# A change to a kernel

A Trainium2 kernel in raw Bass. Each change is traced through the code before it is run; then its result is given, and at the end why.

## The inputs

From the reference program:

~~~python
kernel_name = 'mk_decoder_preln_d1_seqx_r8_6795c0'
~~~

The reference program's inputs, by name, type and shape:

~~~text
x: float32 [128, 64, 128]
ctx_1024: float32 [128, 64, 128]
mask_BxS2_if1: int32 [128, 64]
L0_attn_Wq: float32 [128, 128]
L0_attn_Wk: float32 [128, 128]
L0_attn_Wv: float32 [128, 128]
L0_attn_Wo: float32 [128, 128]
L0_ffn_ln_scale: float32 [128]
L0_ffn_ln_bias: float32 [128]
L0_ffn_gate_w: float32 [8, 128]
L0_ffn_Wg: float32 [8, 128, 256]
L0_ffn_Wu: float32 [8, 128, 256]
L0_ffn_Wd: float32 [8, 256, 128]
L0_ffn_sWg: float32 [128, 256]
L0_ffn_sWu: float32 [128, 256]
L0_ffn_sWd: float32 [256, 128]
~~~

## The kernel

This version passes the check below. Parts that the changes do not touch are left out, as marked.

~~~python
import numpy as np
import concourse.bass as bass
from concourse import mybir
from contextlib import ExitStack
F32 = mybir.dt.float32
BF16 = mybir.dt.bfloat16
I32 = mybir.dt.int32
ALU = mybir.AluOpType
ACT = mybir.ActivationFunctionType
AX = mybir.AxisListType.X
P = 128
SEQS, T, D = 128, 64, 128
TOKENS = SEQS * T
H, DH = 16, 8
HALF = DH // 2
TILES = TOKENS // P
GT = 4
GROUPS = TILES // GT
GS = GT * P // T
GN = GT * P
R, C = 8, 2
E9 = DH + 1
SHARED_FROM = GROUPS + 2
BEHIND = 4
# ... lines 25 to 37 left out
LAG = 3
# ... lines 39 to 69 left out
def on(g):
    return not isinstance(g, int) or 0 <= g < GROUPS
def since(g, first):
    return not isinstance(g, int) or g >= first
def decoder_block(nc, x, ctx, mask, wq, wk, wv, wo, ln_scale, ln_bias, gate_w, wg, wu, wd, swg, swu, swd,
# ... lines 75 to 77 left out
    with ExitStack() as stack:
        def sb(name, shape, dt=F32):
            return stack.enter_context(nc.sbuf_tensor(name, shape, dt))
        banks = [stack.enter_context(nc.psum_tensor(f"bank{n}", [P, 512], F32)) for n in range(8)]
        A_S, A_O, FRONT0, B_S, B_T, B_O, FRONT1 = 0, 1, 2, (3, 4), 5, 6, 7
# ... lines 83 to 95 left out
        before = sb("before", [P, P], BF16)
# ... lines 97 to 103 left out
        a_stat = sb("a_stat", [P, GT, 6])
        a_mv = sb("a_mv", [P, GT, 2])
        a_rs = sb("a_rs", [P, GT])
        a_nm = sb("a_nm", [P, GT])
# ... lines 108 to 111 left out
        phi = sb("phi", [P, GT * 2 * D])
        qT = sb("qT", [P, 2, GN])
# ... lines 114 to 122 left out
        b_stat = sb("b_stat", [P, GT, 6])
        b_mv = sb("b_mv", [P, GT, 2])
        b_rs = sb("b_rs", [P, GT])
        b_nm = sb("b_nm", [P, GT])
        b_xn = sb("b_xn", [P, GT, D])
# ... lines 128 to 140 left out
        c_stat = sb("c_stat", [P, GT, 6])
        c_mv = sb("c_mv", [P, GT, 2])
        c_rs = sb("c_rs", [P, GT])
        c_nm = sb("c_nm", [P, GT])
# ... lines 145 to 174 left out
        s_sg = phi[:, :].rearrange("p (c n) -> p c n", c=CH)
# ... lines 176 to 184 left out
        names = """w_in x_in0 x_in1 x_in2 con_in s_in ffw_in set_z set_ps set_cp set_ps2 set_d
            a_st a_ag a_ve a_pw a_rsd a_xnd a_xnT_ps a_xnTd a_qk_ps a_qkd a_v_ps a_vd a_r2 a_r1 a_rt a_mn a_ex a_ph
            a_qT_ps a_qTd a_kT_ps a_kcd a_qb a_s a_am a_av a_dn a_rc a_yd a_yT_ps a_yTd a_o a_x1
            b_st b_ag b_ve b_pw b_rsd b_xnd b_qT_ps b_qcd b_in b_cT_ps b_cTd b_bi b_kb b_cb b_s b_mx b_mh
            b_e b_eT_ps b_eTd b_av b_rc b_yd b_x2
            c_st c_ag c_ve c_pw c_rsd c_xf c_cp c_v1 c_v2 c_ve2 c_rsd2 c_xfT_ps c_xfTd c_lg_ps c_ch c_lg c_ex c_seld
            c_ps c_posd c_hitd c_atd c_read c_idxd c_tick c_sc0 c_sc1
            t_ch t_done t_spare t_padded
            s_up s_si s_hd s_dn s_ac
            f_in0 f_in1 f_in2 f_in3 f_in4 f_in5 f_in6 f_in7 f_in8 f_xT_ps f_xTd f_up f_si f_hd f_hT_ps f_hTd f_dn f_yd f_tick f_out0 f_out1 f_out2 f_out3 f_out4 f_out5 f_out6 f_out7 f_out8
            y_ld0 y_ld1 y_ld2 y_ld3 y_ad y_sum y_st""".split()
        S = {n: stack.enter_context(nc.semaphore(n)) for n in names}
        c_sc = [S["c_sc0"], S["c_sc1"]]
        f_in = [S[f"f_in{u}"] for u in range(UNROLL)]
        f_out = [S[f"f_out{u}"] for u in range(UNROLL)]
        y_ld = [S[f"y_ld{u}"] for u in range(Y_RING)]
        block = stack.enter_context(nc.Block())
        tok = x.rearrange("(t s) k d -> (s k) t d", s=2)
        tok_out = out.rearrange("(t s) k d -> (s k) t d", s=2)
        ctx_v = ctx.rearrange("b k d -> k b d")
        ctx_p = ctx.rearrange("(t s) k d -> (s k) t d", s=2)
        mixed_v = mixed.rearrange("(o t p) d -> o p t d", o=TOP, p=P)
# ... lines 207 to 214 stand in the diff
                step(s + 1, 1)
            for s in range(last, GROUPS + BEHIND + 1):
                step(s, s % 2)
        def slot_of(g, k):
            return (g, k) if 0 <= k < GS else (g - 1, k + GS) if k < 0 else (g + 1, k - GS)
        def shared_of(s, k):
            return (s - SHARED_FROM) * GS + k if isinstance(s, int) else -1
        def routed_slots(eng, slot):
            for u in range(UNROLL):
                slot(0, u)
            with eng.Fori(1, TURNS) as t:
                for u in range(UNROLL):
                    slot(t, u)
            for u in range(LAG):
                slot(TURNS, u)
        def tile_of(t, u, back):
            t, u = (t, u - back) if u >= back else (t - 1, u - back + UNROLL)
            return None if isinstance(t, int) and not 0 <= t < TURNS else (t, u)
        def is_first(t, u):
            return isinstance(t, int) and t == 0 and u == 0
        @block.sync
        def _(sp):
# ... lines 237 to 240 left out
            sp.dma_start(b_xn[0:E, 0, :], gate_w).then_inc(S["w_in"], 16)
# ... lines 242 to 261 left out
            with sp.Fori(1, GROUPS) as j:
# ... lines 263 to 268 left out
            sp.wait_ge(S["a_s"], GS * GROUPS)
            sp.wait_ge(S["b_s"], GS * GROUPS)
# ... lines 271 to 281 left out
            for m in range(2):
                sp.wait_ge(c_sc[m], 16 * GT * TOP * (GROUPS // 2))
            def load_tile(t, u):
                at = sp.value_load(t_row[0:1, bass.ds(t * UNROLL + u, 1)], min_val=0,
                                   max_val=E * REGION + (SPARE - 1) * P)
                if since(t, 1):
# ... lines 288 to 303 left out
            for i in range(Y_RING, GROUPS):
                sp.wait_ge(S["y_sum"], i - Y_RING + 1)
                load_mixed(i, i % Y_RING)
            sp.wait_ge(S["y_st"], 16 * GROUPS)
        @block.tensor
        def _(pe):
# ... lines 310 to 313 left out
            pe.transpose(banks[1][:, 0:E], b_xn[0:E, 0, :], ident[0:E, 0:E]).then_inc(S["set_ps"], 1)
# ... lines 315 to 318 left out
            def a_norm_T(f, d):
                pe.wait_ge(S["a_xnd"], GT * f + GT)
                if on(d):
                    pe.wait_ge(S["c_lg"], d + 1)
                elif since(f, 1):
# ... lines 324 to 327 left out
            def a_project(f, h):
                if on(h):
                    pe.wait_ge(S["b_cTd"], h + 1)
                elif f >= 1:
                    pe.wait_ge(S["a_qTd"], f)
                pe.wait_ge(S["a_xnTd"], f + 1)
                for m, bank in enumerate((FRONT1, FRONT0)):
                    for t in range(2):
                        n = 2 * m + t
                        ins = pe.matmul(banks[bank][:, t * 2 * D:(t + 1) * 2 * D], a_xnT[:, n * P:(n + 1) * P],
                                        wqkvT[:, 0:2 * D], start=True, stop=True)
                    ins.then_inc(S["a_qk_ps"], 1)
            def a_project_v(f):
                pe.wait_ge(S["a_qkd"], 2 * f + 1)
                for b in range(GS):
                    for c in range(C):
                        ins = pe.matmul(banks[FRONT1][c * T:(c + 1) * T, b * T:(b + 1) * T],
# ... lines 345 to 351 stand in the diff
                elif on(h):
                    pe.wait_ge(S["a_x1"], h + 1)
                else:
                    pe.wait_ge(S["a_vd"], C * f + C)
                v = phi[:, :].rearrange("p (t a d) -> p t a d", t=GT, a=2)
# ... lines 357 to 366 stand in the diff
            def a_scores(a, k, par):
                pe.wait_ge(S["a_qb"], GS * a + k + 1)
                if k == 0:
                    pe.wait_ge(S["a_kcd"], C * a + C)
                if not (isinstance(a, int) and a == 0 and k == 0):
                    pe.wait_ge(S["a_am"], GS * a + k)
                pe.matmul(banks[A_S][:, :], Kc[:, par, k, :, :].rearrange("p c n -> p (c n)"),
                          Qblk[:, k % RING, :, :], start=True, stop=True).then_inc(S["a_s"], 1)
            def a_values_wait(a, k):
                pe.wait_ge(S["a_am"], GS * a + k + 1)
                if k == GS // 2:
                    pe.wait_ge(S["a_yd"], GT * a + 2)
                elif k == 0:
                    pe.wait_ge(S["a_vd"], C * a + C)
                    if since(a, 1):
# ... lines 382 to 395 left out
            def a_out(h, f):
# ... lines 397 to 401 left out
                for t in range(GT):
                    ins = pe.matmul(banks[FRONT1][:, t * D:(t + 1) * D], a_yT[:, t * P:(t + 1) * P], woT[:, :],
                                    start=True, stop=True)
                ins.then_inc(S["a_o"], 1)
            def b_ctx_T(h, a):
                pe.wait_ge(S["b_in"], B_LOADS * 16 * (h + 1))
                if not isinstance(h, int) or h >= 1:
                    pe.wait_ge(S["b_qcd"], C * h)
                else:
                    pe.wait_ge(S["a_qTd"], a + 1)
                for b in range(GS // 2):
                    ins = pe.transpose(banks[FRONT1][:, b * P:(b + 1) * P], ctxP[:, b, :], ident)
                ins.then_inc(S["b_cT_ps"], 1)
            def b_norm_T(h, f):
                pe.wait_ge(S["b_xnd"], GT * h + GT)
                if on(f):
                    pe.wait_ge(S["a_qTd"], f + 1)
                for t in range(GT):
                    ins = pe.transpose(banks[FRONT1][:, t * P:(t + 1) * P], b_xn[:, t, :], ident)
                ins.then_inc(S["b_qT_ps"], 1)
            def b_scores(b, k, par):
# ... lines 423 to 426 left out
                if not (isinstance(b, int) and b == 0 and k < 2):
# ... lines 428 to 434 left out
            def b_probs_T(b, k):
                pe.wait_ge(S["b_e"], GS * b + k + 1)
                if since(b, 1) or k >= 1:
# ... lines 438 to 441 left out
            def b_values_wait(b, k):
# ... lines 443 to 445 left out
                elif k == 0:
                    pe.wait_ge(S["b_cb"], 4 * b + 4)
                    if since(b, 1):
# ... lines 449 to 454 left out
            def c_norm_T(c, h, par):
                pe.wait_ge(S["c_xf"], GT * c + GT)
                if on(h):
                    pe.wait_ge(S["a_x1"], h + 1)
                for t in range(GT):
                    ins = pe.transpose(banks[FRONT1][:, t * P:(t + 1) * P], c_row[:, par, t, 0, 0:D], ident)
                ins.then_inc(S["c_xfT_ps"], 1)
            def c_logits(c, f, d):
                if on(f):
                    pe.wait_ge(S["a_kcd"], C * f + C)
                elif on(d):
                    pe.wait_ge(S["c_read"], d + 1)
                pe.wait_ge(S["c_xfTd"], 2 * c + 2)
                for t in range(GT):
                    ins = pe.matmul(banks[FRONT0][:, t * E:(t + 1) * E], c_xfT[:, t * P:(t + 1) * P], gateT[:, :],
                                    start=True, stop=True)
                ins.then_inc(S["c_lg_ps"], 1)
            def c_positions(d, h):
                pe.wait_ge(S["c_seld"], d + 1)
                if on(h):
                    pe.wait_ge(S["a_yTd"], h + 1)
                bank = banks[FRONT0]
                pe.matmul(bank[:, 0:GT * E], before[:, :], c_sel[:, :, :].rearrange("p t e -> p (t e)"),
                          start=True, stop=False, skip_group_check=True)
                for t in range(GT - 1):
                    later = GT - 1 - t
                    pe.matmul(bank[:, (t + 1) * E:GT * E], ones[:, :],
                              c_sel[:, t:t + 1, :].to_broadcast([P, later, E]), start=False, stop=False,
                              skip_group_check=True)
                for t in range(GT):
                    ins = pe.matmul(bank[:, GT * E:(GT + 1) * E], ones[:, :], c_sel[:, t, :], start=False,
                                    stop=(t == GT - 1), skip_group_check=True)
                ins.then_inc(S["c_ps"], 1)
            def s_up(i):
                if i == 0:
                    pe.wait_ge(S["s_in"], 3 * 16)
                    pe.wait_ge(S["a_yd"], GT * GROUPS)
                    pe.wait_ge(S["b_eTd"], GS * GROUPS)
# ... lines 493 to 499 left out
            def s_down(i):
# ... lines 501 to 503 left out
                else:
                    pe.wait_ge(S["b_yd"], 8 * GROUPS)
# ... lines 506 to 509 left out
                ins.then_inc(S["s_dn"], 1)
            def step(s, par):
                f, a, h, b, c, d = s + 1, s, s - 1, s - 2, s - 3, s - BEHIND
                odd = 1 - par
                for k in range(GS):
                    if k == 0 and on(h):
                        b_ctx_T(h, a)
                    if k == 0 and on(f):
                        a_norm_T(f, d)
                    if k == 1 and on(f):
                        a_project(f, h)
                    if k == 2 and on(f):
                        a_project_v(f)
                    if k == 2 and on(h):
# ... lines 524 to 537 stand in the diff
                        b_scores(b, k, par)
                    last_b, n = slot_of(b, k - 1)
                    if on(last_b):
                        b_probs_T(last_b, n)
                    next_a, m = slot_of(a, k + 1)
                    if on(next_a):
                        a_scores(next_a, m, odd if m == 0 else par)
                    if on(a):
                        a_values_wait(a, k)
                    if on(last_b):
                        b_values_wait(last_b, n)
                    for r in range(R):
                        if on(a):
                            ins_a = a_values(k, par, r)
                        if on(last_b):
                            ins_b = b_values(n, par if k else odd, r)
                    if on(a):
# ... lines 555 to 560 stand in the diff
                    if i in range(1, GROUPS + 1):
                        s_down(i - 1)
            steps(pe, step)
            pe.wait_ge(S["s_ac"], GROUPS)
            pe.wait_ge(S["ffw_in"], (2 + CH) * 16)
            pe.wait_ge(S["t_done"], 1)
            def tile_T(t, u):
                n = t * UNROLL + u
                pe.wait_ge(f_in[u], 16 * t + 16)
                if not is_first(t, u):
                    pe.wait_ge(S["f_xTd"], n)
                pe.transpose(banks[F_X][:, 0:P], f_x[:, u, 0:D], ident).then_inc(S["f_xT_ps"], 1)
            def expert_of(t, u):
                return pe.value_load(t_expert[0:1, bass.ds(t * UNROLL + u, 1)], min_val=0, max_val=E - 1)
# ... lines 575 to 595 left out
            def slot(t, u):
                last, third = tile_of(t, u, 1), tile_of(t, u, LAG)
                if u == 0 and last:
                    experts[-1] = expert_of(*last)
                if last:
                    tile_up(*last, experts[u - 1])
# ... lines 602 to 613 left out
        def _(act):
            act.wait_ge(S["set_ps"], 1)
            act.copy(wqkvT[:, :], banks[0][:, 0:3 * D]).then_inc(S["set_cp"], 1)
            act.copy(woT[:, :], banks[0][:, 3 * D:4 * D]).then_inc(S["set_cp"], 1)
            act.wait_ge(S["set_ps2"], 1)
            act.copy(gate_sum[:, :], banks[1][:, E:2 * E]).then_inc(S["set_cp"], 1)
# ... lines 620 to 622 left out
            def normalise(i, src, rs, nm, dst, s_rs, s_xn):
                act.wait_ge(s_rs, i + 1)
                for t in range(GT):
                    act.activation(dst(t), src(t), ACT.Identity, bias=nm[:, t:t + 1], scale=rs[:, t:t + 1]).then_inc(s_xn, 1)
            def x_tile(i):
                return lambda t: X[:, bass.ds(i * GT + t, 1), :].rearrange("p o d -> p (o d)")
            def a_norm(f):
                if since(f, 1):
                    act.wait_ge(S["a_xnT_ps"], f)
                normalise(f, x_tile(f), a_rs, a_nm, lambda t: a_xn[:, t, :], S["a_rsd"], S["a_xnd"])
            def a_norm_evac(f):
                act.wait_ge(S["a_xnT_ps"], f + 1)
                act.copy(a_xnT[:, :], banks[FRONT0][:, :]).then_inc(S["a_xnTd"], 1)
            def a_qk_evac(f):
                if since(f, 1):
                    act.wait_ge(S["a_ph"], f)
                for m, bank in enumerate((FRONT1, FRONT0)):
                    act.wait_ge(S["a_qk_ps"], 2 * f + m + 1)
                    act.copy(qk[:, m * GN:(m + 1) * GN], banks[bank][:, :]).then_inc(S["a_qkd"], 1)
            def a_v_evac(f, par):
                if since(f, 2):
                    act.wait_ge(S["a_av"], GS * (f - 1))
                act.wait_ge(S["a_v_ps"], f + 1)
                for c in range(C):
                    rows = slice(c * T, (c + 1) * T)
                    act.copy(Vblk[rows, par, :, :, c, 0:DH],
                             banks[FRONT1][rows, :].rearrange("p (b r e) -> p b r e", r=R, e=DH))\
                        .then_inc(S["a_vd"], 1)
            def a_exp(f):
                act.wait_ge(S["a_rt"], 2 * f + 2)
# ... lines 653 to 674 stand in the diff
                    act.wait_ge(S["b_av"], GS * (h - 1))
                src = ctxD[:, :, :].rearrange("p b (c r q e) -> p c q b r e", c=C, q=2, e=DH)
                for q in range(2):
                    act.activation(Cblk[:, par, :, :, c, q, 0:DH], src[:, c, q], ACT.Copy, scale=halves[:, q:q + 1])\
                        .then_inc(S["b_cb"], 1)
            def b_norm_evac(h, par):
                act.wait_ge(S["b_qT_ps"], h + 1)
                if since(h, 2):
                    act.wait_ge(S["b_s"], GS * (h - 1))
                for c in range(C):
                    act.copy(Qc[c * T:(c + 1) * T, par, :, c, :], halves_of(FRONT1, c)).then_inc(S["b_qcd"], 1)
            def b_exp(b, k):
                act.wait_ge(S["b_mh"], GS * b + k + 1)
                for r in range(R):
# ... lines 689 to 692 left out
            def b_probs_evac(b, k):
                act.wait_ge(S["b_eT_ps"], GS * b + k + 1)
                act.copy(ExT[:, k % 2].rearrange("p r c q -> p (r c q)"), banks[B_T][:, :]).then_inc(S["b_eTd"], 1)
            def c_norm(c, par):
                if since(c, 2):
                    act.wait_ge(c_sc[par], 16 * TOP * GT // 2 * (c - par))
                normalise(c, x_tile(c), c_rs, c_nm, lambda t: c_row[:, par, t, 0, 0:D], S["c_rsd"], S["c_xf"])
            def c_norm_evac(c, par):
                act.wait_ge(S["c_xfT_ps"], c + 1)
                if since(c, 1):
                    act.wait_ge(S["c_lg_ps"], c)
                act.copy(c_xfT[:, :], banks[FRONT1][:, :]).then_inc(S["c_xfTd"], 1)
                act.copy(xfT[:, bass.ds(c * GN, GN)], banks[FRONT1][:, :]).then_inc(S["c_xfTd"], 1)
            def c_second_row(c, par):
                act.wait_ge(S["c_xf"], GT * c + GT)
                act.copy(c_row[:, par, :, 1, 0:D], c_row[:, par, :, 0, 0:D]).then_inc(S["c_cp"], 1)
# ... lines 709 to 717 left out
            def step(s, par):
                e, f, a, h, b, c, d = s + 2, s + 1, s, s - 1, s - 2, s - 3, s - BEHIND
                odd = 1 - par
                for k in range(GS):
                    if k == 0 and on(f):
                        a_norm_evac(f)
                    if k == 1 and on(f):
                        a_qk_evac(f)
                    if k == 2 and on(f):
                        a_v_evac(f, odd)
                    if k == 2 and on(h):
                        a_out_evac(h)
                    if k == 3 and on(c):
                        c_norm(c, odd)
# ... lines 732 to 738 stand in the diff
                    if on(g):
                        b_probs_evac(g, n)
                    if k == 4 and on(c):
# ... lines 742 to 759 stand in the diff
                n = t * UNROLL + u
                act.wait_ge(S["f_xT_ps"], n + 1)
                act.copy(f_xT[:, u % 3, :], banks[F_X][:, 0:P]).then_inc(S["f_xTd"], 1)
            def tile_silu(t, u):
                act.wait_ge(S["f_up"], t * UNROLL + u + 1)
                act.activation(f_sg[:, u % 3, :], banks[F_UP[u % 3]][:, 0:INTER], ACT.Silu).then_inc(S["f_si"], 1)
            def tile_end(t, u):
                act.wait_ge(S["f_dn"], t * UNROLL + u + 1)
                act.activation(f_y[:, u, :], banks[F_O][:, 0:D], ACT.Copy, scale=f_x[:, u, D:D + 1]).then_inc(S["f_yd"], 1)
            def slot(t, u):
                for stage, back in ((tile_silu, 1), (tile_T_evac, 0), (tile_end, 3)):
                    tile = tile_of(t, u, back)
                    if tile:
                        stage(*tile)
            routed_slots(act, slot)
            for i in range(GROUPS):
# ... lines 776 to 778 left out
        def _(pool):
# ... lines 780 to 802 left out
            def rsqrt(i, rs, nm, s_ve, s_pw, s_rs):
                pool.wait_ge(s_ve, 2 * i + 2)
                pool.tensor_tensor(rs[:, :], rs[:, :], minus_half[:, :], ALU.pow).then_inc(s_pw, 1)
                pool.wait_ge(s_pw, i + 1)
                pool.tensor_tensor(nm[:, :], nm[:, :], rs[:, :], ALU.mult).then_inc(s_rs, 1)
            def c_variance(c):
                pool.wait_ge(S["c_rsd"], c + 1)
                pool.tensor_tensor(c_rs2[:, :], c_mv[:, :, 1], c_rs[:, :], ALU.mult).then_inc(S["c_v1"], 1)
                pool.wait_ge(S["c_v1"], c + 1)
                pool.tensor_tensor(c_rs2[:, :], c_rs2[:, :], c_rs[:, :], ALU.mult).then_inc(S["c_v2"], 1)
# ... lines 813 to 816 left out
            def build(dst, src, k):
                return pool.tensor_tensor(dst[:, k % RING, :, :], src[:, k * T:(k + 1) * T].rearrange("p (o n) -> p o n", o=1)
                                          .to_broadcast([P, R, T]), rows, ALU.mult)
            def a_block(g, k, par):
                if k == 0:
                    pool.wait_ge(S["a_qTd"], g + 1)
                if since(g, 1) or k >= RING:
                    pool.wait_ge(S["a_s"], GS * g + k - RING + 1)
                build(Qblk, qT[:, par, :], k).then_inc(S["a_qb"], 1)
            def b_block(g, k, par):
                if k == 0:
                    pool.wait_ge(S["b_cTd"], g + 1)
                if since(g, 1) or k >= RING:
                    pool.wait_ge(S["b_s"], GS * g + k - RING + 1)
                build(Kblk, ctxT[:, par, :], k).then_inc(S["b_kb"], 1)
            def a_rope(f):
                pool.wait_ge(S["a_qkd"], 2 * f + 2)
                if since(f, 1):
                    pool.wait_ge(S["a_kT_ps"], f)
                src = qk[:, :].rearrange("p (n s f) -> p n s f", s=2, f=HALF)
                dst = phi[:, :].rearrange("p (n s f) -> p n s f", s=2, f=HALF)
                for half in range(2):
                    pool.tensor_tensor(dst[:, :, half, :], src[:, :, 1 - half, :],
                                       sin.rearrange("p (o f) -> p o f", o=1).to_broadcast([P, GT * 2 * H, HALF]),
                                       ALU.mult).then_inc(S["a_r2"], 1)
            def c_scatter(d, par, t):
                if t == 0:
# ... lines 844 to 846 left out
                    if since(d, 1):
# ... lines 848 to 853 left out
            def step(s, par):
                e, f, a, h, b, c, d = s + 2, s + 1, s, s - 1, s - 2, s - 3, s - BEHIND
                odd = 1 - par
                for k in range(GS):
                    if k == 6 and on(h):
                        rsqrt(h, b_rs, b_nm, S["b_ve"], S["b_pw"], S["b_rsd"])
                    if k < 5 and on(a):
                        a_block(a, k + 3, par)
                    for n in {6: (0, 1), 7: (2,)}.get(k, ()):
                        if on(f):
                            a_block(f, n, odd)
                    g, n = slot_of(b, k + 3)
                    if on(g):
                        b_block(g, n, odd if n < 3 else par)
                    if k == 2 and on(f):
                        a_rope(f)
                    if k == 2 and on(c):
# ... lines 871 to 877 stand in the diff
                    if k < 2 and on(d - 1):
                        c_scatter(d - 1, odd, k + 2)
            steps(pool, step)
            def tile_scatter(t, u):
                pool.wait_ge(S["f_yd"], t * UNROLL + u + 1)
                if not is_first(t, u):
                    pool.wait_ge(S["f_tick"], t * UNROLL + u)
                carry_wait(0).then_inc(S["f_tick"], 1)
                pool.indirect_dma_start(mixed[:, :],
                                        bass.IndirectOffsetOnAxis(ap=f_x[:, u, D + 1:D + 2].bitcast(I32), axis=0),
                                        f_y[:, u, :], None, bounds_check=TOP * TOKENS - 1, oob_is_err=False)\
                    .then_inc(f_out[u], 16)
            def slot(t, u):
                tile = tile_of(t, u, LAG)
                if tile:
                    tile_scatter(*tile)
            routed_slots(pool, slot)
        @block.vector
        def _(dve):
            dve.wait_ge(S["set_z"], 1)
            dve.memset(pad[:, D + 1:D + 2].bitcast(I32), NOWHERE).then_inc(S["set_d"], 1)
            dve.wait_ge(S["con_in"], 16)
            dve.tensor_copy(before[:, :], const("before")).then_inc(S["set_d"], 1)
            dve.tensor_copy(c_base[:, :], const("region")).then_inc(S["set_d"], 1)
            dve.tensor_copy(c_place[:, :, :].rearrange("p t n -> p (t n)"), const("place")).then_inc(S["set_d"], 1)
            dve.wait_ge(S["w_in"], 7 * 16)
            dve.wait_ge(S["set_ps"], 1)
            dve.tensor_scalar(gateT[:, :], banks[1][:, 0:E], lnp[:, 0:1], None, ALU.mult).then_inc(S["set_d"], 1)
            dve.tensor_scalar(rot[:, P:P + E], banks[1][:, 0:E], lnp[:, 1:2], None, ALU.mult).then_inc(S["set_d"], 1)
            dve.wait_ge(S["set_cp"], 3)
            def statistics(i, src, stat, mv, rs, nm, s_st, s_ag, s_ve):
                for t in range(GT):
                    dve.bn_stats(stat[:, t, :], src(t)).then_inc(s_st, 1)
                dve.wait_ge(s_st, GT * i + GT)
                dve.memset(rs[:, :], LN_EPS)
                for t in range(GT):
                    dve.bn_aggr(mv[:, t, :], stat[:, t, :]).then_inc(s_ag, 1)
                dve.wait_ge(s_ag, GT * i + GT)
                dve.tensor_tensor(rs[:, :], rs[:, :], mv[:, :, 1], ALU.add).then_inc(s_ve, 1)
                dve.tensor_scalar(nm[:, :], mv[:, :, 0], -1.0, None, ALU.mult).then_inc(s_ve, 1)
            def x_tile(i):
                return lambda t: X[:, bass.ds(i * GT + t, 1), :].rearrange("p o d -> p (o d)")
            def a_statistics(f):
                dve.wait_ge(S["x_in2" if since(f, X_FIRST // GT) else "x_in1" if f else "x_in0"], 16)
                statistics(f, x_tile(f), a_stat, a_mv, a_rs, a_nm, S["a_st"], S["a_ag"], S["a_ve"])
            def a_rotate(f):
                dve.wait_ge(S["a_qkd"], 2 * f + 2)
                n = GT * 2 * H * 2
                dve.tensor_tensor(rot[:, :].rearrange("p (n f) -> p n f", f=HALF),
                                  qk[:, :].rearrange("p (n f) -> p n f", f=HALF),
                                  cos.rearrange("p (o f) -> p o f", o=1).to_broadcast([P, n, HALF]), ALU.mult)\
                    .then_inc(S["a_r1"], 1)
            def a_rotate2(f):
                dve.wait_ge(S["a_r1"], f + 1)
                dve.wait_ge(S["a_r2"], 2 * f + 2)
                for half, op in ((0, ALU.subtract), (1, ALU.add)):
                    v = rot[:, :].rearrange("p (n s f) -> p n s f", s=2, f=HALF)[:, :, half, :]
                    w = phi[:, :].rearrange("p (n s f) -> p n s f", s=2, f=HALF)[:, :, half, :]
                    dve.tensor_tensor(v, v, w, op).then_inc(S["a_rt"], 1)
            def a_feature(f):
                dve.wait_ge(S["a_ex"], f + 1)
                dve.scalar_tensor_tensor(phi[:, :], rot[:, :], 0.0, qk[:, :], ALU.max, ALU.add).then_inc(S["a_ph"], 1)
            def a_mask(a, k):
                dve.wait_ge(S["a_s"], GS * a + k + 1)
                dve.tensor_tensor(Am[:, k % 2, :].rearrange("p (r n) -> p r n", n=T),
                                  banks[A_S][:, :].rearrange("p (r n) -> p r n", n=T),
                                  causal.rearrange("p (o n) -> p o n", o=1).to_broadcast([P, R, T]), ALU.mult)\
                    .then_inc(S["a_am"], 1)
            def a_divide(g, m):
# ... lines 947 to 949 left out
                dve.wait_ge(S["a_dn"], 2 * g + m + 1)
                dve.reciprocal(a_rec[:, :, :], a_den[:, :, :]).then_inc(S["a_rc"], 1)
                dve.wait_ge(S["a_rc"], 2 * g + m + 1)
                if m == 0 and since(g, 1):
                    dve.wait_ge(S["a_yT_ps"], g)
                for t in range(2):
                    dst = a_y[:, 2 * m + t, :].rearrange("p (c r e) -> p r c e", c=C, e=DH)
                    src = num[:, t, :, 0:DH].rearrange("p (r c) e -> p r c e", c=C)
                    rec = a_rec[:, t, :].rearrange("p (r c o) -> p r c o", c=C, o=1).to_broadcast([P, R, C, DH])
                    dve.tensor_tensor(dst, src, rec, ALU.mult).then_inc(S["a_yd"], 1)
            def a_residual(h):
                dve.wait_ge(S["a_o"], h + 1)
                xs = X[:, group(h), :]
                dve.tensor_tensor(xs, xs, banks[FRONT1][:, :].rearrange("p (t d) -> p t d", t=GT), ALU.add)\
                    .then_inc(S["a_x1"], 1)
# ... lines 965 to 970 stand in the diff
                if since(h, 2):
                    dve.wait_ge(S["b_s"], GS * (h - 1))
                dve.scalar_tensor_tensor(ctxT[:, par, :], maskB[:, :], 0.0, banks[FRONT1][:, :], ALU.not_equal, ALU.mult)\
                    .then_inc(S["b_cTd"], 1)
                dve.tensor_scalar(bias_row[:, par, :], maskB[0:1, :], 0.0, MASKED, ALU.is_equal, ALU.mult)\
                    .then_inc(S["b_bi"], 1)
            def b_max(b, k):
                dve.wait_ge(S["b_s"], GS * b + k + 1)
                dve.tensor_reduce(mx[:, k, :], banks[B_S[k % 2]][:, :].rearrange("p (r n) -> p r n", n=T), AX, ALU.max)\
                    .then_inc(S["b_mx"], 1)
                dve.wait_ge(S["b_mx"], GS * b + k + 1)
                dve.tensor_scalar(shift[:, k, :], mx[:, k, :], -SCALE, None, ALU.mult).then_inc(S["b_mh"], 1)
            def b_divide(g, m):
                dve.wait_ge(S["b_av"], GS * g + (m + 1) * (GS // 2))
                num = banks[B_O][:, 0:2 * H * E9].rearrange("p (t n e) -> p t n e", t=2, e=E9)
                dve.reciprocal(b_rec[:, :, :], num[:, :, :, DH]).then_inc(S["b_rc"], 1)
                dve.wait_ge(S["b_rc"], 2 * g + m + 1)
                for t in range(2):
                    for c in range(C):
                        dst = b_y[:, t, :].rearrange("p (c r q e) -> p c r q e", c=C, q=2, e=DH)[:, c]
                        src = num[:, t, :, 0:DH].rearrange("p (r c q) e -> p c r q e", c=C, q=2)[:, c]
                        rec = b_rec[:, t, :].rearrange("p (r c q o) -> p c r q o", c=C, q=2, o=1)[:, c]\
                            .to_broadcast([P, R // 2, 2, DH])
                        ins = dve.tensor_tensor(dst, src, rec, ALU.mult)
                        ins.then_inc(S["b_yd"], 1)
                dve.wait_ge(S["b_yd"], 8 * g + 4 * m + 4)
                xs = X[:, bass.ds(g * GT + 2 * m, 2), :]
                dve.tensor_tensor(xs, xs, b_y[:, :, :], ALU.add).then_inc(S["b_x2"], 1)
                if m == 1:
                    dve.wait_ge(S["b_x2"], 2 * g + 2)
            def c_statistics(c):
                statistics(c, x_tile(c), c_stat, c_mv, c_rs, c_nm, S["c_st"], S["c_ag"], S["c_ve"])
            def per_token(v):
                return v.rearrange("p (t o) -> p t o", o=1).to_broadcast([P, GT, E])
            def per_expert(v):
                return v.rearrange("p (o e) -> p o e", o=1).to_broadcast([P, GT, E])
            def c_chain(c):
                def chain(ins, n):
                    ins.then_inc(S["c_ch"], 1)
                    dve.wait_ge(S["c_ch"], C_STEPS * c + n)
                return chain
            hit = c_hit[:, 0, :, :]
            def c_softmax(c):
                chain = c_chain(c)
                dve.wait_ge(S["c_rsd2"], c + 1)
                dve.wait_ge(S["c_lg_ps"], c + 1)
                logits = banks[FRONT0][:, 0:GT * E].rearrange("p (t e) -> p t e", e=E)
                chain(dve.tensor_tensor(c_p[:, :, :], logits, per_token(c_rs2[:, :]), ALU.mult), 1)
                chain(dve.tensor_tensor(c_p[:, :, :], c_p[:, :, :], per_expert(gate_sum[:, :]), ALU.add), 2)
                chain(dve.tensor_reduce(c_m[:, :], c_p[:, :, :], AX, ALU.max), 3)
                dve.tensor_tensor(c_p[:, :, :], c_p[:, :, :], per_token(c_m[:, :]), ALU.subtract).then_inc(S["c_lg"], 1)
            def c_best_of(c, n, chain, at):
                chain(dve.tensor_reduce(c_best[:, n, :], c_t[:, :, :], AX, ALU.max), at)
                chain(dve.tensor_tensor(hit, c_t[:, :, :], per_token(c_best[:, n, :]), ALU.is_equal), at + 1)
                chain(dve.tensor_tensor(hit, hit, per_expert(order), ALU.mult), at + 2)
                chain(dve.tensor_reduce(c_m[:, :], hit, AX, ALU.max), at + 3)
                chain(dve.tensor_tensor(c_pick[:, n, :, :], per_expert(order), per_token(c_m[:, :]), ALU.is_equal), at + 4)
            def c_probabilities(d):
# ... lines 1029 to 1032 left out
                chain(dve.tensor_tensor(c_t[:, :, :], c_p[:, :, :], per_token(c_m[:, :]), ALU.mult), 6)
            def c_first(d):
                chain = c_chain(d)
                c_best_of(d, 0, chain, 7)
                chain(dve.scalar_tensor_tensor(c_t[:, :, :], c_pick[:, 0, :, :], -2.0, c_t[:, :, :], ALU.mult, ALU.add), 12)
# ... lines 1038 to 1040 left out
            def c_weights(d, par):
                chain = c_chain(d)
                chain(dve.scalar_tensor_tensor(c_m[:, :], c_best[:, 0, :], TOP_EPS, c_best[:, 1, :], ALU.add, ALU.add), 18)
                chain(dve.reciprocal(c_m[:, :], c_m[:, :]), 19)
                dve.tensor_tensor(c_row[:, par, :, :, D].rearrange("p t n -> p n t"), c_best[:, :, :],
                                  c_m[:, :].rearrange("p (o t) -> p o t", o=1).to_broadcast([P, TOP, GT]), ALU.mult)
                chain(dve.tensor_copy(c_row[:, par, :, :, D + 1:ROW].bitcast(I32).rearrange("p t n o -> p t (n o)"),
                                      c_place[:, :, :]), 20)
                chain(dve.tensor_scalar(c_place[:, :, :], c_place[:, :, :], float(GN), None, ALU.add), C_STEPS)
            def c_index(d, par):
# ... lines 1051 to 1056 left out
                dve.tensor_tensor(c_hit[:, :, :, :], c_pick[:, :, :, :],
                                  c_pos[:, :, :].rearrange("p (o t) e -> p o t e", o=1).to_broadcast([P, TOP, GT, E]),
                                  ALU.mult).then_inc(S["c_hitd"], 1)
# ... lines 1060 to 1064 left out
            def table():
# ... lines 1066 to 1070 left out
                dve.wait_ge(S["c_read"], GROUPS)
# ... lines 1072 to 1074 left out
                link(dve.tensor_tensor(t_cnt[:, :], c_base[0:1, :], const("region")[0:1, :], ALU.subtract))
# ... lines 1076 to 1079 left out
                link(dve.tensor_tensor(t_sq[:, :, :], const("upto")[0:1, :].rearrange("p (a b) -> p a b", b=E),
                                       nt.to_broadcast([1, E, E]), ALU.mult))
# ... lines 1082 to 1085 left out
                link(dve.tensor_tensor(t_ge[:, :, :], t_ge[:, :, :], nt.to_broadcast(by_tile), ALU.mult))
                link(dve.tensor_reduce(t_st[:, :], t_ge[:, :, :], AX, ALU.add))
                link(dve.tensor_tensor(t_st[:, :], tile_n, t_st[:, :], ALU.subtract))
                link(dve.tensor_scalar(t_st[:, :], t_st[:, :], float(P), None, ALU.mult))
                link(dve.scalar_tensor_tensor(t_row[:, :], t_e[:, :], float(REGION), t_st[:, :], ALU.mult, ALU.add))
                dve.tensor_scalar(t_expert[:, :], t_e[:, :], float(E - 1), None, ALU.min).then_inc(S["t_done"], 1)
            def s_hidden(i):
                for c in range(CH):
                    dve.wait_ge(S["s_si"], i * CH + c + 1)
                    dve.tensor_tensor(s_h[:, i % 2, c, :], s_sg[:, c, :], banks[S_UP[c][1]][:, :], ALU.mult)\
# ... lines 1096 to 1101 left out
            def step(s, par):
                e, f, a, h, b, c, d = s + 2, s + 1, s, s - 1, s - 2, s - 3, s - BEHIND
                odd = 1 - par
                for k in range(GS):
# ... lines 1106 to 1120 left out
                    if i in range(GROUPS):
                        s_hidden(i)
                    if i in range(1, GROUPS + 1):
                        s_add(i - 1)
                    if k == 0 and on(h):
                        b_context(h, odd)
                    if k == 0 and on(d):
                        c_probabilities(d)
                    if k == 1 and on(c):
                        c_statistics(c)
                    if k == 2 and on(f):
                        a_rotate(f)
                    if k == 2 and on(d):
                        c_first(d)
                    if k == 3 and on(h):
                        a_residual(h)
                    if k == 3 and on(f):
                        a_rotate2(f)
# ... lines 1139 to 1153 stand in the diff
            def hidden(t, u):
                dve.wait_ge(S["f_si"], t * UNROLL + u + 1)
                dve.tensor_tensor(f_h[:, u % 3, :], f_sg[:, u % 3, :], banks[F_UP[u % 3]][:, INTER:2 * INTER],
                                  ALU.mult).then_inc(S["f_hd"], 1)
            def hidden_evac(t, u):
                dve.wait_ge(S["f_hT_ps"], t * UNROLL + u + 1)
                dve.tensor_copy(f_hT[:, u % 3, :], banks[F_HT[u % 3]][:, 0:INTER]).then_inc(S["f_hTd"], 1)
            def slot(t, u):
                for stage, back in ((hidden, 1), (hidden_evac, 2)):
                    tile = tile_of(t, u, back)
                    if tile:
                        stage(*tile)
            routed_slots(dve, slot)
            for i in range(GROUPS):
# ... lines 1168 to 1194 left out
~~~

## The check

Each version is built for the chip and then run in the instruction-level simulator with its race detector on. The run must end, and the outputs must be finite and agree with the reference within bounds. A version can fail by a data race, a semaphore race, a deadlock, NaN or inf, wrong values, a read of memory that it has not written, or a refusal by the build. The simulator fills memory that was never written with NaN and refuses most reads of bytes that still belong to an earlier tile.

## Change 1, to the kernel above

~~~diff
--- before.py
+++ after.py
@@ -207,8 +207,8 @@
         def group(i):
             return bass.ds(i * GT, GT)
         def steps(eng, step):
-            first, last = BEHIND + 2, GROUPS - 2
-            for s in range(-2, first):
+            first, last = BEHIND + 2, GROUPS - BEHIND
+            for s in range(-3, first):
                 step(s, s % 2)
             with eng.Fori(first, last - 1, 2) as s:
                 step(s, 0)
@@ -345,7 +345,7 @@
                                         a_xnT[:, b * T:(b + 1) * T],
                                         wqkvT[:, 2 * D + c * T:2 * D + (c + 1) * T], start=True, stop=True)
                 ins.then_inc(S["a_v_ps"], 1)
-            def a_qk_T(f, h, c, d):
+            def a_q_T(f, h, c):
                 pe.wait_ge(S["a_ph"], f + 1)
                 if on(c):
                     pe.wait_ge(S["c_xfTd"], 2 * c + 2)
@@ -357,10 +357,12 @@
                 for t in range(GT):
                     ins = pe.transpose(banks[FRONT1][:, t * P:(t + 1) * P], v[:, t, 0, :], ident)
                 ins.then_inc(S["a_qT_ps"], 1)
+            def a_k_T(f, h, d):
                 if on(d):
                     pe.wait_ge(S["c_read"], d + 1)
                 elif on(h):
                     pe.wait_ge(S["a_yTd"], h + 1)
+                v = phi[:, :].rearrange("p (t a d) -> p t a d", t=GT, a=2)
                 for t in range(GT):
                     ins = pe.transpose(banks[FRONT0][:, t * P:(t + 1) * P], v[:, t, 1, :], ident)
                 ins.then_inc(S["a_kT_ps"], 1)
@@ -524,14 +526,10 @@
                         a_out_T(h, f, d)
                     if k == 3 and on(h):
                         a_out(h, f)
-                    if k == 4 and on(d):
-                        c_positions(d, h)
                     if k == 4 and on(c):
                         c_norm_T(c, h, odd)
                     if k == 5 and on(f):
-                        a_qk_T(f, h, c, d)
-                    if k == 6 and on(c):
-                        c_logits(c, f, d)
+                        a_q_T(f, h, c)
                     if k == 7 and on(h):
                         b_norm_T(h, f)
                     if on(b):
@@ -555,6 +553,12 @@
                         ins_a.then_inc(S["a_av"], 1)
                     if on(last_b):
                         ins_b.then_inc(S["b_av"], 1)
+                    if k == 4 and on(d):
+                        c_positions(d, h)
+                    if k == 5 and on(f):
+                        a_k_T(f, h, d)
+                    if k == 6 and on(c):
+                        c_logits(c, f, d)
                     i = shared_of(s, k)
                     if i in range(GROUPS):
                         s_up(i)
@@ -653,22 +657,20 @@
                 act.activation(qk[:, :], rot[:, :], ACT.Relu, scale=-1.0).then_inc(S["a_mn"], 1)
                 act.wait_ge(S["a_mn"], f + 1)
                 act.activation(qk[:, :], qk[:, :], ACT.Exp, scale=-1.0).then_inc(S["a_ex"], 1)
-            def a_qk_T_evac(f, par):
+            def a_q_T_evac(f, par):
                 act.wait_ge(S["a_qT_ps"], f + 1)
                 if since(f, 2):
                     act.wait_ge(S["a_qb"], GS * (f - 1))
+                act.copy(qT[:, par, :], banks[FRONT1][:, :]).then_inc(S["a_qTd"], 1)
+            def a_k_T_evac(f, par):
+                act.wait_ge(S["a_kT_ps"], f + 1)
+                if since(f, 2):
                     act.wait_ge(S["a_s"], GS * (f - 1))
-                act.copy(qT[:, par, :], banks[FRONT1][:, :]).then_inc(S["a_qTd"], 1)
-                act.wait_ge(S["a_kT_ps"], f + 1)
                 for c in range(C):
                     act.copy(Kc[c * T:(c + 1) * T, par, :, c, :], halves_of(FRONT0, c)).then_inc(S["a_kcd"], 1)
             def a_out_evac(h):
                 act.wait_ge(S["a_yT_ps"], h + 1)
                 act.copy(a_yT[:, :], banks[FRONT0][:, :]).then_inc(S["a_yTd"], 1)
-            def b_norm(h):
-                if since(h, 1):
-                    act.wait_ge(S["b_qT_ps"], h)
-                normalise(h, x_tile(h), b_rs, b_nm, lambda t: b_xn[:, t, :], S["b_rsd"], S["b_xnd"])
             def b_context(h, par, c):
                 act.wait_ge(S["b_in"], B_LOADS * 16 * (h + 1))
                 if since(h, 2):
@@ -732,7 +734,9 @@
                     if k == 4 and on(f):
                         a_exp(f)
                     if k == 5 and on(f):
-                        a_qk_T_evac(f, odd)
+                        a_q_T_evac(f, odd)
+                    if k == 6 and on(f):
+                        a_k_T_evac(f, odd)
                     if k == 7 and on(h):
                         b_norm_evac(h, odd)
                     g, n = slot_of(b, k - 1)
@@ -742,18 +746,16 @@
                         c_norm_evac(c, odd)
                     if on(b):
                         b_exp(b, k)
-                    if k == 4 and on(c):
+                    if k == 5 and on(c):
                         c_second_row(c, odd)
                     if shared_of(s, k) in range(GROUPS):
                         s_silu(shared_of(s, k))
-                    if k in (3, 6) and on(h):
-                        b_context(h, odd, k // 6)
-                    if k == 6 and on(h):
-                        b_norm(h)
+                    if k in (3, 7) and on(h):
+                        b_context(h, odd, k // 7)
+                    if k == 6 and on(e):
+                        a_norm(e)
                     if k == 7 and on(c):
                         c_exp(c)
-                    if k == 7 and on(e):
-                        a_norm(e)
             steps(act, step)
             act.wait_ge(S["s_ac"], GROUPS)
             def tile_T_evac(t, u):
@@ -871,7 +873,7 @@
                         rsqrt(c, c_rs, c_nm, S["c_ve"], S["c_pw"], S["c_rsd"])
                     if k == 4 and on(c):
                         c_variance(c)
-                    if k == 7 and on(e):
+                    if k == 3 and on(e):
                         rsqrt(e, a_rs, a_nm, S["a_ve"], S["a_pw"], S["a_rsd"])
                     if k >= 6 and on(d):
                         c_scatter(d, par, k - 6)
@@ -965,6 +967,13 @@
                 dve.wait_ge(S["a_x1"], h + 1)
             def b_statistics(h):
                 statistics(h, x_tile(h), b_stat, b_mv, b_rs, b_nm, S["b_st"], S["b_ag"], S["b_ve"])
+            def b_norm(h):
+                if since(h, 1):
+                    dve.wait_ge(S["b_qT_ps"], h)
+                dve.wait_ge(S["b_rsd"], h + 1)
+                for t in range(GT):
+                    dve.tensor_scalar(b_xn[:, t, :], x_tile(h)(t), b_mv[:, t, 0:1], b_rs[:, t:t + 1], ALU.subtract, ALU.mult)\
+                        .then_inc(S["b_xnd"], 1)
             def b_context(h, par):
                 dve.wait_ge(S["b_cT_ps"], h + 1)
                 dve.wait_ge(S["b_in"], B_LOADS * 16 * (h + 1))
@@ -1139,15 +1148,17 @@
                     if k == 3 and on(d):
                         c_second(d)
                     if k == 4 and on(d):
+                        c_weights(d, par)
+                    if k == 5 and on(d):
                         c_index(d, par)
-                    if k == 4 and isinstance(s, int) and s == GROUPS + BEHIND - 1:
+                    if k == 5 and isinstance(s, int) and s == GROUPS + BEHIND - 1:
                         table()
                     if k == 5 and on(h):
                         b_statistics(h)
-                    if k == 6 and on(d):
-                        c_weights(d, par)
-                    if k == 6 and on(e):
-                        a_statistics(e)
+                    if k == 6 and on(h):
+                        b_norm(h)
+                    if k == 7 and on(s + 3):
+                        a_statistics(s + 3)
                     if k == 7 and on(c):
                         c_softmax(c)
             steps(dve, step)
~~~

### Trace

1. The hunks, in order.
   - `steps`: the peeled prologue starts at s = -3 and the dynamic loop ends two steps earlier.
   - PE: `a_qk_T` splits into `a_q_T` (FRONT1, `a_qT_ps`) and `a_k_T` (FRONT0, `a_kT_ps`). `c_positions`, `a_k_T` and `c_logits` move behind the value matmuls.
   - ACT: the evacuation splits into `a_q_T_evac` (k=5) and `a_k_T_evac` (k=6). `b_norm` leaves ACT. `c_second_row` moves to k=5, the second `b_context` to k=7, and `a_norm(e)` from k=7 to k=6.
   - Pool: `rsqrt(e, a_rs, a_nm, ...)` moves from k=7 to k=3.
   - DVE: a new `b_norm` uses `b_mv`, `b_rs`, `b_xn`, `b_xnd`. `c_weights` goes to k=4, `c_index` and `table` to k=5, `b_norm` to k=6. `a_statistics(s + 3)` at k=7 replaces `a_statistics(e)` at k=6.

2. Loop bounds. TOKENS = 8192, TILES = 64, GROUPS = 16, GS = 8. `first` = 6; `last` was 14 and is 12. `Fori(6, 11, 2)` runs s = 6, 8, 10, so steps 6 to 11, then the Python loop runs 12 to 20. The largest symbolic `s + 3` is 14, a valid group; at s = 12 it is 15, and at s = 13 `on(16)` drops it. At s = -3 par is 1 and only `a_statistics(0)` runs. Every group 0 to 15 gets its statistics once. The bounds close.

3. PE split. `a_q_T` waits `a_ph` and, where c exists, `c_xfTd >= 2c+2`, which ACT posts at k=4. `a_k_T` rebuilds `v`, follows `a_q_T` on the same queue, and waits `c_read >= d+1` or `a_yTd >= h+1` before writing FRONT0. `c_read` comes from DVE; lines 1051 to 1056 and 1060 to 1064 of `c_index` are left out, but `c_index` now sits at DVE k=5, fed by `c_positions` at PE k=4. `c_logits` at k=6 waits `a_kcd >= 2f+2`, posted by `a_k_T_evac` at the head of ACT's k=6. No cycle is seen among these.

4. ACT split. The qT copy keeps `a_qb >= GS*(f-1)`, and Pool's `a_block` is the reader of `qT`. The Kc copy keeps `a_s >= GS*(f-1)`, and `a_scores` is the reader of `Kc`. Each wait stayed with the buffer it protects. The second `b_context` at k=7 still posts `b_cb` before the next step's `b_values_wait`, which asks `4*b + 4` at k=0. This closes.

5. The new DVE `b_norm`. It waits `b_rsd >= h+1`, posted by Pool's second `rsqrt` instruction, which itself waits `b_pw`, so `b_rs` is final. `b_mv` is covered by the `b_ag` wait inside `statistics`. The result (x - mean) * rs equals the removed `x*rs + nm`. Overwriting `b_xn` waits `b_qT_ps >= h`. The [P,1] operands are both fp32 in SBUF, legal for VectorE. Pool's `rsqrt(h)` needs `b_ve` from DVE k=5, so k=6 does not wait in a circle.

6. `c_weights` ahead of `c_index`. It uses `c_best`, finished by `c_second` at k=3, and advances `c_place` and `c_row`. The chain numbers 18 to C_STEPS still follow `c_second`. The left-out lines of `c_index` and `c_scatter` prevent a full check; nothing printed conflicts.

7. `a_statistics(s + 3)` against the single-buffered `a_rs` and `a_nm`. The allocations are `a_rs = sb("a_rs", [P, GT])` and the same for `a_nm`: one copy, no parity. `statistics` writes them with `dve.memset(rs[:, :], LN_EPS)`, the add into `rs`, and `dve.tensor_scalar(nm[:, :], ...)`. Its waits are only the `x_in` semaphore, `s_st` and `s_ag`, the last two raised by DVE itself. The readers and writers elsewhere are Pool's `rsqrt` (rewrites `rs`, then `nm`) and ACT's `normalise` (`bias=nm`, `scale=rs`). Question: what makes group i+1's memset wait for group i's `rsqrt` and `a_norm`?

8. Old order, first trips. At s = -2, `a_statistics(0)` ran at k=6, with `rsqrt(0)` and `a_norm(0)` at k=7. At s = -1, f = 0, DVE met `a_rotate(0)` at k=2, whose `a_qkd >= 2` depends on the chain `a_norm(0)` -> `a_xnd` -> `a_norm_T(0)` -> `a_norm_evac` -> `a_project` -> `a_qk_evac`. Only then came `a_statistics(1)` at k=6. That chain was the ordering, with no wait of its own inside `statistics`.

9. New order, first trips. DVE at s = -3, k=7 runs `a_statistics(0)`; `a_ve` reaches 2. At s = -2: e = 0, f = -1, a = -2, h = -3, b = -4, c = -5, d = -6. On DVE every printed block guarded by f, a, h, c or d is off. The next printed work is `a_statistics(1)` at k=7, which waits `x_in1 >= 16`. Pool at s = -2, k=3 runs `rsqrt(0)`: wait `a_ve >= 2`, then `pow` on `a_rs`, wait `a_pw >= 1`, then the multiply that reads `a_rs` and writes `a_nm`. ACT at s = -2, k=6 runs `a_norm(0)`, waiting `a_rsd >= 1`. DVE waits on none of `a_pw`, `a_rsd`, `a_xnd`, nor on anything derived from them, before the memset of `a_rs` for group 1.

10. Could the `x_in1` load supply the order? The SP lines issuing it (237 to 261) are left out, as are 1106 to 1120 of DVE's step. Neither is touched by the change, and in the old schedule neither needed to guard this pair. The printed code gives no edge. The overview page of the Trainium skill says engines run in parallel and meet only through semaphores, so DVE's issue position at k=7 is no order against ACT's k=6.

11. Middle trip, s = 6. ACT's `a_norm(8)` at k=6 stands after `b_exp(b, 6)` and before ACT's k=7 work. DVE's `a_statistics(9)` at k=7 follows `b_norm(5)`, which waits only on Pool's `b_rsd` and PE's `b_qT_ps`. `a_mask(a, 7)` depends through `a_s` on Pool's `a_qb`, and `a_kcd` for that group is from the previous step. The required ACT edge, past `a_norm(8)`, is absent from the printed lines here as well. The Pool side may be ordered through `a_block(a, 7)` at Pool k=4, after `rsqrt(8)`, but the ACT read is not. The next DVE wait carrying that edge is `a_rotate(8)` in step 7, k=2, which comes after the memset. The last such pair, s = 12 with `a_norm(14)` and `a_statistics(15)`, has the same shape.

12. Consequence. The memset of `a_rs` for group 1 and Pool's `pow` and multiply for group 0, and ACT's reads of `a_rs` and `a_nm`, touch the same SBUF bytes with no ordering. Timing could also spoil values, but the race detector meets the unordered accesses first, in the prologue. Progress is not blocked: `a_ve` waits are greater-or-equal and only DVE raises it, so no hang or ambiguous increment precedes it.

13. Weighing. The splits, the moved banks and the new `b_norm` close on the printed waits. Running statistics one group further ahead without a second copy of `a_rs` and `a_nm`, or a wait on their consumers, does not close. It occurs as early as s = -2. The forecast is a data race on `a_rs`/`a_nm`, with some doubt left only for unseen lines.

Verdict before the run: it fails with a data race (chance of passing: 5 in 100).

### Result

The version failed with a data race.

~~~text
RaceCondition: Single-core race (core 0)
WRITE(a_rs) without proper synchronization with prior op WRITE(a_rs) which is Pool instruction #28, but this WRITE is only synchronized with Pool instructions through #26.
Prior Instruction I-8235 :  PL TensorTensor wait:S[a_ve]>=2 out=[dt.float32@a_rs_set:[[4, 128], [1, 4]]] in=[dt.float32@a_rs_set:[[4, 128], [1, 4]], dt.float32@minus_half_set:[[4, 128], [1, 4]]] op=AluOpType.pow  update:S[a_pw]++1
Current Instruction I-9566 : DVE Memset wait:S[a_st]>=8 out=[dt.float32@a_rs_set:[[4, 128], [1, 4]]] mode=Const constant=925353388 
~~~

## Trying a fix

Steps 7 and 9 found it: the DVE Memset with a_st>=8 is group 1's, and Pool #28 is the pow for group 0, while DVE is synchronized only through #26. The repair must wait for the last consumer, ACT's a_xnd, which follows both Pool instructions through a_rsd.

~~~diff
--- before.py
+++ after.py
@@ -922,4 +922,6 @@
             def a_statistics(f):
                 dve.wait_ge(S["x_in2" if since(f, X_FIRST // GT) else "x_in1" if f else "x_in0"], 16)
+                if since(f, 1):
+                    dve.wait_ge(S["a_xnd"], GT * f)
                 statistics(f, x_tile(f), a_stat, a_mv, a_rs, a_nm, S["a_st"], S["a_ag"], S["a_ve"])
             def a_rotate(f):
~~~

GT * f counts exactly the activations of groups 0 to f-1, so both a_rs and a_nm are free. The new wait at DVE k=7 needs ACT's a_norm at k=6 of the same step, whose printed producers stand at DVE k=6 or earlier, so no cycle appears. The new b_norm already waits for b_rsd. The remaining risk is a second fault, hidden so far, around the moved c_weights and c_index or in left-out waits. Chance of passing: 77 in 100.

The patched version passed the check.

The pass confirms that the consumer wait closes the race and that no second fault was hidden behind it; the patched version was not run on a chip. It cures the fault. Because it stands before all of `statistics`, it also holds back four `bn_stats` that touch neither `a_rs` nor `a_nm`, giving up that overlap; directly before the memset would do. No other printed place needs mending.

## Why change 1 failed

The deciding rule comes from the message and the Trainium skill's architecture overview: engines run in parallel and only semaphores order them. In the passing kernel, `a_rotate(0)` stood before `a_statistics(1)`, and its wait on `a_qkd` followed from `a_norm(0)`. A chip could be harmed, since the memset may overwrite group 0's scale before it is used. Chip result: not run.

The trace in hindsight. The forecast was right, by the true cause. Steps 7 and 9 decided it: `statistics` has no consumer wait, and at s = -2 nothing on DVE replaces the old `a_rotate` edge.

One sentence of step 11 is false: `a_rotate(8)` is not the next DVE wait that carries the ACT edge. In step 7 at k = 0, DVE's `b_context(6)` waits `b_cT_ps`, PE's `b_ctx_T(6)` behind it waits `b_qcd >= C*h` = 12, and ACT posts that in `b_norm_evac(5)` at k = 7 of step 6, after `a_norm(8)`. That wait also comes after the memset, so the conclusion of step 11 stands.

Steps 3, 6, 10 and 11 leaned on left-out lines (`c_index`, SP loads, parts of the DVE step). The result settles step 10 for the first pair: no hidden edge supplied the order. The middle-trip claim in step 11 was not separately reported, though the repair's wait applies there as well. The patched version settles the doubts on the PE and ACT splits, `b_norm` and the early `c_weights` in the simulator only.

To carry over. When a change moves a producer a group earlier over a single-buffered tile, look for the wait that orders its first overwrite after the previous group's readers and writers on other engines, including one that used to come indirectly from work issued in between.
